# A change to a kernel

A Trainium2 kernel in Tile for eight cores. Each change is traced through the code before it is run; then its result is given, and at the end why.

## The inputs

From the reference program:

~~~python
kernel_name = 'mk_prb_d1_jaxref_r4_87b623'
~~~

The reference program's inputs, by name, type and shape, before any split over the cores:

~~~text
L0_attn_x: bfloat16 [16, 512, 256]
L0_attn_Wq: bfloat16 [256, 256]
L0_attn_bq: bfloat16 [256]
L0_attn_Wk: bfloat16 [256, 256]
L0_attn_bk: bfloat16 [256]
L0_attn_Wv: bfloat16 [256, 256]
L0_attn_bv: bfloat16 [256]
L0_attn_Wo: bfloat16 [256, 256]
L0_attn_bo: bfloat16 [256]
L0_ffn_gate_w: bfloat16 [8, 256]
L0_ffn_beta: bfloat16 [8]
L0_ffn_gate_proj_w: bfloat16 [8, 256, 512]
L0_ffn_up_proj_w: bfloat16 [8, 256, 512]
L0_ffn_down_proj_w: bfloat16 [8, 512, 256]
L0_ffn_shared_gate_w: bfloat16 [1, 256, 512]
L0_ffn_shared_up_w: bfloat16 [1, 256, 512]
L0_ffn_shared_down_w: bfloat16 [1, 512, 256]
~~~

## The kernel

This version passes the check below.

~~~python
import contextlib
import concourse.bass as bass
import concourse.tile as tile
from concourse.ap import dram_disjoint_views
from concourse import mybir
from concourse.libnrt import PhysicalAddress, get_dma_mask_from_physical, logical_to_physical_core_id
BF = mybir.dt.bfloat16
F32 = mybir.dt.float32
I32 = mybir.dt.int32
AF = mybir.ActivationFunctionType
OP = mybir.AluOpType
AX = mybir.AxisListType
PSUM = bass.MemoryType.PSUM
def input_shard_spec():
    return {"L0_attn_x": (("core_a", "core_b", "hbm"), None, None)}
def to_core0(tc, cc, sem, every, src, stores):
    for arm in tc.SwitchCoreId([mybir.EngineType.Pool, mybir.EngineType.SP], n=256):
        r = arm.logical % 8
        chip = [logical_to_physical_core_id(arm.logical - r + i, arm.node_id_4, trn_type="TRN2") for i in range(8)]
        masks = [get_dma_mask_from_physical(c, chip[0]) for c in chip]
        to = PhysicalAddress.from_phys(chip[0])
        cc.remote_dma(every[r], src, remote_sem=sem, pid=to.pnc, routing_id=to.rid, dma_engine_mask=masks[r])
        if r == 0:
            cc.wait_inc(sem, sum(bin(m).count("1") for m in masks), acquire=[each for _, each in stores])
            for dst, rows in stores:
                tc.nc.sync.dma_start(out=dst, in_=rows)
def kernel(tc, ins, outs):
    nc = tc.nc
    x = ins["L0_attn_x"]
    out = outs[0]
    NT = 8
    NSL = 23
    NS = 21
    PE_MASK, POOL_MASK = (0, 2), (5, 6)
    TANH = 12
    RL_MIN, RL_MAX = 1e-30, 1e20
    U32 = mybir.dt.uint32
    with (
        tc.tile_pool(name="const", bufs=1) as cp,
        tc.tile_pool(name="wt", bufs=1) as wp,
        tc.tile_pool(name="act", bufs=1) as ap_,
        tc.tile_pool(name="work", bufs=3) as work,
        tc.tile_pool(name="big", bufs=3) as big,
        tc.tile_pool(name="pb", bufs=8, space=PSUM) as pb,
    ):
        every = ap_.tile([128, 8 * NT * 256], BF, name="every")
        xs = every[:, 0:2048].rearrange("p (j d) -> p j d", d=256)
        xT = every[:, 2048:4096].rearrange("p (k t) -> p k t", k=2)
        xnT = every[:, 4096:6144].rearrange("p (k t) -> p k t", k=2)
        xrow = every[:, 6144:10304].bitcast(F32).rearrange("p (j k w) -> p j k w", k=2, w=130)
        xv = x[:, :, :].rearrange("b (j p) d -> p (b j) d", p=128)
        for h in range(4):
            (nc.sync if h % 2 == 0 else nc.scalar).dma_start(out=xs[:, 2 * h:2 * h + 2, :], in_=xv[:, 2 * h:2 * h + 2, :])
        gwn = cp.tile([8, 256], BF, name="gwn")
        nc.sync.dma_start(out=gwn[:], in_=ins["L0_ffn_gate_w"][:, :])
        wn, bcol = {}, {}
        for n, b in (("Wk", "bk"), ("Wq", "bq"), ("Wv", "bv"), ("Wo", None)):
            o = 10304 + 512 * len(wn)
            wn[n] = every[:, o:o + 512].rearrange("p (c i) -> p c i", c=2)
            nc.sync.dma_start(out=wn[n][:], in_=ins["L0_attn_" + n][:, :].rearrange("(c p) i -> p c i", p=128))
            if b:
                bcol[b] = cp.tile([128, 2], BF, name=b)
                nc.sync.dma_start(out=bcol[b][:], in_=ins["L0_attn_" + b][:].rearrange("(c p) -> p c", p=128))
            if n == "Wk":
                betab = cp.tile([1, 8], BF, name="betab")
                nc.sync.dma_start(out=betab[:], in_=ins["L0_ffn_beta"][:].rearrange("(o d) -> o d", o=1))
        bor = cp.tile([1, 256], BF, name="bor")
        nc.sync.dma_start(out=bor[:], in_=ins["L0_attn_bo"][:].rearrange("(o d) -> o d", o=1))
        xg = nc.dram_tensor("xg_buf", [NSL * 128, 130], F32)
        yb = nc.dram_tensor("y_buf", [2048, 256], BF)
        wall = wp.tile([128, 9, 3072], BF, name="wall", tag="wall")
        def expert_weights(e):
            g_ = ins["L0_ffn_shared_gate_w"][0] if e == 8 else ins["L0_ffn_gate_proj_w"][e]
            u_ = ins["L0_ffn_shared_up_w"][0] if e == 8 else ins["L0_ffn_up_proj_w"][e]
            d_ = ins["L0_ffn_shared_down_w"][0] if e == 8 else ins["L0_ffn_down_proj_w"][e]
            nc.sync.dma_start(out=wall[:, e, 0:1024].rearrange("p (k m) -> p k m", k=2), in_=g_.rearrange("(k p) m -> p k m", p=128))
            nc.sync.dma_start(out=wall[:, e, 1024:2048].rearrange("p (k m) -> p k m", k=2), in_=u_.rearrange("(k p) m -> p k m", p=128))
            nc.sync.dma_start(out=wall[:, e, 2048:3072].rearrange("p (k m) -> p k m", k=4), in_=d_.rearrange("(k p) m -> p k m", p=128))
        def scatter(group, **kw):
            i = nc.gpsimd.indirect_dma_start(**kw).ins
            tc.declare_no_dep(i, group=group, reason="scatters of a group write distinct rows")
            tc.add_to_no_dep_group(group, i)
        ENG = mybir.EngineType
        stack = contextlib.ExitStack()
        start = contextlib.ExitStack()
        start.enter_context(tc.manual_schedule(engines={ENG.PE, ENG.Activation, ENG.DVE, ENG.Pool}))
        epst = cp.tile([128, 1], F32, name="epst")
        nc.vector.memset(epst[:], 1e-5)
        warm = cp.tile([128, 1], F32, name="warm")
        nc.scalar.activation(out=warm[:], in_=epst[:], func=AF.Sqrt)
        ident = cp.tile([128, 128], BF, name="ident")
        nc.gpsimd.memset(ident[:], 0.0)
        nc.gpsimd.affine_select(out=ident[:], in_=ident[:], pattern=[[-1, 128]], compare_op=OP.not_equal,
                                fill=1.0, base=0, channel_multiplier=1)
        pidx = cp.tile([128, 1], I32, name="pidx")
        nc.gpsimd.iota(pidx[:], pattern=[[0, 1]], base=0, channel_multiplier=1)
        io8 = cp.tile([128, 8], I32, name="io8")
        nc.gpsimd.iota(io8[:], pattern=[[1, 8]], base=0, channel_multiplier=0)
        iosl = cp.tile([1, NSL], I32, name="iosl")
        nc.gpsimd.iota(iosl[:], pattern=[[1, NSL]], base=0, channel_multiplier=0)
        zt = cp.tile([128, 130], F32, name="zt")
        nc.gpsimd.memset(zt[:], 0.0)
        nc.gpsimd.memset(zt[:, 129:130].bitcast(I32), 1 << 20)
        nc.sync.dma_start(out=xg[:, :].rearrange("(i p) f -> p i f", p=128), in_=zt[:].unsqueeze(1).to_broadcast([128, NSL, 130]))
        for e in (8, 0, 1, 2, 3, 4, 5, 6, 7):
            expert_weights(e)
        ones = cp.tile([128, 128], BF, name="ones")
        nc.gpsimd.memset(ones[:], 1.0)
        tri = cp.tile([128, 128], BF, name="tri")
        nc.gpsimd.memset(tri[:], 1.0)
        nc.gpsimd.affine_select(out=tri[:], in_=tri[:], pattern=[[1, 128]], compare_op=OP.is_gt, fill=0.0, base=0, channel_multiplier=-1)
        nc.gpsimd.iota(xrow[:, :, :, 129].bitcast(I32), pattern=[[256, NT], [1, 2]], base=0, channel_multiplier=2)
        onesf = cp.tile([128, 8], F32, name="onesf")
        nc.gpsimd.memset(onesf[:], 1.0)
        zrow = cp.tile([1, 128], BF, name="zrow")
        nc.gpsimd.memset(zrow[:], 0.0)
        win = cp.tile([128, 256], BF, name="win")
        nc.gpsimd.memset(win[:], 1.0)
        nc.gpsimd.affine_select(out=win[:, 0:128], in_=win[:, 0:128], pattern=[[1, 128]], compare_op=OP.is_ge, fill=0.0, base=0, channel_multiplier=-1)
        nc.gpsimd.affine_select(out=win[:, 128:256], in_=win[:, 128:256], pattern=[[-1, 128]], compare_op=OP.is_ge, fill=0.0, base=0, channel_multiplier=1)
        wneg = cp.tile([128, 2, 256], BF, name="wneg")
        nc.gpsimd.tensor_scalar(out=wneg[:], in0=win[:].unsqueeze(1).to_broadcast([128, 2, 256]), scalar1=-1.0, scalar2=1e30, op0=OP.add, op1=OP.mult)
        v1 = ap_.tile([128, NT, 16, 17], BF, name="v1")
        nc.gpsimd.memset(v1[:, :, :, 16:17], 1.0)
        bit = cp.tile([128, 1], I32, name="bit")
        nc.vector.tensor_single_scalar(out=bit[:], in_=pidx[:], scalar=16, op=OP.bitwise_and)
        iof = cp.tile([128, 8], F32, name="iof")
        nc.vector.tensor_copy(out=iof[:], in_=io8[:])
        bitf = cp.tile([128, 1], F32, name="bitf")
        nc.vector.tensor_copy(out=bitf[:], in_=bit[:])
        io128 = cp.tile([128, 8], F32, name="io128")
        nc.vector.tensor_scalar(out=io128[:], in0=iof[:], scalar1=128.0, scalar2=None, op0=OP.mult)
        msk = cp.tile([128, 2], F32, name="msk")
        nc.vector.tensor_scalar(out=msk[:, 1:2], in0=bitf[:], scalar1=0.25 / 16.0, scalar2=None, op0=OP.mult)
        nc.vector.tensor_scalar(out=msk[:, 0:1], in0=bitf[:], scalar1=-0.25 / 16.0, scalar2=0.25, op0=OP.mult, op1=OP.add)
        ioslf = cp.tile([1, NSL], F32, name="ioslf")
        nc.vector.tensor_copy(out=ioslf[:], in_=iosl[:])
        mv = cp.tile([128, NT, 2], F32, name="mv")
        rstd = cp.tile([128, NT], F32, name="rstd")
        nmr = cp.tile([128, NT], F32, name="nmr")
        xn = xrow[:, :, 0, 0:128].bitcast(BF)
        wT = {}
        def transposed(src, dst, hh, evac):
            ps = pb.tile([128, 2, 512], BF, name="pst", tag="b")
            for k in range(2):
                for jj in range(4):
                    nc.tensor.transpose(out=ps[:, k, jj * 128:(jj + 1) * 128], in_=src[:, hh * 4 + jj, k * 128:(k + 1) * 128], identity=ident[:])
            if evac == 0:
                nc.scalar.activation(out=dst[:, :, hh * 512:(hh + 1) * 512], in_=ps[:], func=AF.Copy)
            else:
                nc.vector.tensor_copy(out=dst[:, :, hh * 512:(hh + 1) * 512], in_=ps[:])
        def wtrans(n):
            ps = pb.tile([128, 2, 256], BF, name="psw", tag="b")
            for k in range(2):
                for c in range(2):
                    nc.tensor.transpose(out=ps[:, k, c * 128:(c + 1) * 128], in_=wn[n][:, c, k * 128:(k + 1) * 128], identity=ident[:])
            wT[n] = wp.tile([128, 2, 256], BF, name="T" + n)
            if n != "Wv":
                nc.scalar.activation(out=wT[n][:], in_=ps[:], func=AF.Copy)
            else:
                nc.vector.tensor_copy(out=wT[n][:], in_=ps[:])
        def normalised(j, scalar):
            if scalar:
                nc.scalar.activation(out=xn[:, j, :], in_=xs[:, j, :], func=AF.Identity, bias=nmr[:, j:j + 1], scale=rstd[:, j:j + 1])
            else:
                nc.vector.tensor_scalar(out=xn[:, j, :], in0=xs[:, j, :], scalar1=mv[:, j, 0:1], scalar2=rstd[:, j:j + 1],
                                        op0=OP.subtract, op1=OP.mult)
        psl = pb.tile([128, NT, 8], F32, name="psl", tag="b")
        def logits(hh):
            for j in range(4 * hh, 4 * hh + 4):
                for k in range(2):
                    nc.tensor.matmul(psl[:, j, :], lhsT=xT[:, k, j * 128:(j + 1) * 128], rhs=gwT[:, k, :], start=(k == 0), stop=(k == 1))
        transposed(xs, xT, 0, 0)
        transposed(xs, xT, 1, 0)
        psg = pb.tile([128, 2, 8], BF, name="psg", tag="b")
        for k in range(2):
            nc.tensor.transpose(out=psg[:, k, :], in_=gwn[:, k * 128:(k + 1) * 128], identity=ident[0:8, 0:8])
        gwT = cp.tile([128, 2, 8], BF, name="gwT")
        nc.scalar.activation(out=gwT[:], in_=psg[:], func=AF.Copy)
        for j in range(NT):
            st = work.tile([128, 6], F32, name="st")
            nc.vector.bn_stats(out=st[:], in_=xs[:, j, :])
            nc.vector.bn_aggr(out=mv[:, j, :], in_=st[:])
        nc.scalar.activation(out=rstd[:], in_=mv[:, :, 1], func=AF.Sqrt, bias=epst[:], scale=1.0)
        nc.vector.reciprocal(out=rstd[:], in_=rstd[:])
        nc.vector.scalar_tensor_tensor(out=nmr[:], in0=mv[:, :, 0], scalar=-1.0, in1=rstd[:], op0=OP.mult, op1=OP.mult)
        pss = pb.tile([128, 2, 8], F32, name="pss", tag="b")
        for k in range(2):
            nc.tensor.matmul(pss[:, 0, :], lhsT=ones[:], rhs=gwT[:, k, :], start=(k == 0), stop=(k == 1))
        nc.tensor.matmul(pss[:, 1, :], lhsT=ones[0:1, :], rhs=betab[:], start=True, stop=True)
        gsum = cp.tile([128, 2, 8], F32, name="gsum")
        nc.scalar.activation(out=gsum[:], in_=pss[:], func=AF.Copy)
        logits(0)
        logits(1)
        for j in range(4):
            normalised(j, True)
        wtrans("Wk")
        wtrans("Wq")
        transposed(xn, xnT, 0, 0)
        nc.scalar.activation(out=warm[:], in_=epst[:], func=AF.Tanh)
        for j in range(4):
            nc.gpsimd.tensor_copy(out=xrow[:, j, 1, 0:128], in_=xrow[:, j, 0, 0:128])
        bqm = cp.tile([128, 2, 2], F32, name="bqm")
        for c in range(2):
            nc.gpsimd.tensor_scalar(out=bqm[:, c, :], in0=msk[:], scalar1=bcol["bq"][:, c:c + 1], scalar2=None, op0=OP.mult)
        bkf = cp.tile([128, 2], F32, name="bkf")
        nc.gpsimd.tensor_copy(out=bkf[:], in_=bcol["bk"][:])
        lg = cp.tile([128, NT, 8], F32, name="lg")
        nc.vector.tensor_tensor(out=lg[:], in0=gsum[:, 0, :].unsqueeze(1).to_broadcast([128, NT, 8]),
                                in1=mv[:, :, 0:1].to_broadcast([128, NT, 8]), op=OP.mult)
        nc.vector.tensor_tensor(out=lg[:], in0=psl[:], in1=lg[:], op=OP.subtract)
        nc.vector.tensor_tensor(out=lg[:], in0=lg[:], in1=rstd[:].unsqueeze(2).to_broadcast([128, NT, 8]), op=OP.mult)
        lb = cp.tile([128, NT, 8], F32, name="lb")
        nc.vector.tensor_tensor(out=lb[:], in0=lg[:], in1=gsum[:, 1, :].unsqueeze(1).to_broadcast([128, NT, 8]), op=OP.add)
        m8 = cp.tile([128, NT, 8], F32, name="m8")
        ix = cp.tile([128, NT, 8], U32, name="ix")
        for j in range(NT):
            nc.vector.max(out=m8[:, j, :], in_=lb[:, j, :])
        for j in range(NT):
            nc.vector.max_index(out=ix[:, j, :], in_max=m8[:, j, :], in_values=lb[:, j, :])
        ixf = cp.tile([128, NT, 2], F32, name="ixf")
        nc.vector.tensor_copy(out=ixf[:], in_=ix[:, :, 0:2])
        oh = cp.tile([128, NT, 2, 8], F32, name="oh")
        nc.vector.tensor_tensor(out=oh[:], in0=iof[:].unsqueeze(1).unsqueeze(1).to_broadcast([128, NT, 2, 8]),
                                in1=ixf[:].unsqueeze(3).to_broadcast([128, NT, 2, 8]), op=OP.is_equal)
        mask = cp.tile([128, NT, 8], BF, name="mask")
        nc.vector.tensor_tensor(out=mask[:], in0=oh[:, :, 0, :], in1=oh[:, :, 1, :], op=OP.add)
        ptot = pb.tile([128, 8], F32, name="ptot", tag="b")
        pf = pb.tile([128, NT, 8], F32, name="pf", tag="b")
        for j in range(NT):
            nc.tensor.matmul(ptot[:], lhsT=ones[:], rhs=mask[:, j, :], start=(j == 0), stop=(j == NT - 1))
        nc.tensor.matmul(pf[:], lhsT=tri[:], rhs=mask[:], start=True, stop=False)
        for d in range(1, NT):
            nc.tensor.matmul(pf[:, d:NT, :], lhsT=ones[:], rhs=mask[:, 0:NT - d, :], start=False, stop=False, skip_group_check=True)
        nc.tensor.matmul(pf[:], lhsT=zrow[:], rhs=mask[0:1], start=False, stop=True)
        tmp = cp.tile([128, NT, 2, 8], F32, name="tmp")
        nc.vector.tensor_tensor(out=tmp[:], in0=oh[:], in1=lg[:].unsqueeze(2).to_broadcast([128, NT, 2, 8]), op=OP.mult)
        lsel = cp.tile([128, NT, 2], F32, name="lsel")
        nc.vector.reduce_sum(out=lsel[:], in_=tmp[:], axis=AX.X)
        nc.scalar.activation(out=lsel[:], in_=lsel[:], func=AF.Tanh, scale=0.5)
        normalised(4, False)
        normalised(5, False)
        gt = cp.tile([128, 8, 8], F32, name="gt")
        nc.vector.tensor_tensor(out=gt[:], in0=ptot[:].unsqueeze(2).to_broadcast([128, 8, 8]), in1=io128[:].unsqueeze(1).to_broadcast([128, 8, 8]), op=OP.is_gt)
        ntl = cp.tile([128, 8], F32, name="ntl")
        nc.vector.reduce_sum(out=ntl[:], in_=gt[:], axis=AX.X)
        nc.vector.tensor_scalar(out=ntl[:], in0=ntl[:], scalar1=1.0, scalar2=None, op0=OP.max)
        cum = cp.tile([128, 8], F32, name="cum")
        rls = cp.tile([128, NT, 16], F32, name="rls")
        nc.vector.tensor_tensor_scan(out=cum[:], data0=onesf[:], data1=ntl[:], initial=0.0, op0=OP.mult, op1=OP.add)
        base = cp.tile([128, 8], F32, name="base")
        nc.vector.tensor_tensor(out=base[:], in0=cum[:], in1=ntl[:], op=OP.subtract)
        slot = cp.tile([128, NT, 8], F32, name="slot")
        nc.vector.scalar_tensor_tensor(out=slot[:], in0=base[:].unsqueeze(1).to_broadcast([128, NT, 8]), scalar=128.0, in1=pf[:], op0=OP.mult, op1=OP.add)
        tmq = cp.tile([128, NT, 2, 8], F32, name="tmq")
        nc.vector.tensor_tensor(out=tmq[:], in0=oh[:], in1=slot[:].unsqueeze(2).to_broadcast([128, NT, 2, 8]), op=OP.mult)
        posf = cp.tile([128, NT, 2], F32, name="posf")
        nc.vector.reduce_sum(out=posf[:], in_=tmq[:], axis=AX.X)
        posi = cp.tile([128, NT, 2], I32, name="posi")
        nc.vector.tensor_copy(out=posi[:], in_=posf[:])
        nc.vector.tensor_scalar(out=xrow[:, :, :, 128], in0=lsel[:], scalar1=0.25, scalar2=0.25, op0=OP.mult, op1=OP.add)
        normalised(6, False)
        normalised(7, False)
        for j in range(NT):
            if j >= 4:
                nc.gpsimd.tensor_copy(out=xrow[:, j, 1, 0:128], in_=xrow[:, j, 0, 0:128])
            for k in range(2):
                scatter("xg", out=xg[:, :], out_offset=bass.IndirectOffsetOnAxis(ap=posi[:, j, k:k + 1].bitcast(U32), axis=0),
                        in_=xrow[:, j, k, :], in_offset=None)
        ge = cp.tile([1, NSL, 7], F32, name="ge")
        nc.vector.tensor_tensor(out=ge[:], in0=ioslf[:].unsqueeze(2).to_broadcast([1, NSL, 7]), in1=cum[0:1, 0:7].unsqueeze(1).to_broadcast([1, NSL, 7]), op=OP.is_ge)
        eidf = cp.tile([1, NSL], F32, name="eidf")
        nc.vector.reduce_sum(out=eidf[:], in_=ge[:], axis=AX.X)
        eid = cp.tile([1, NSL], I32, name="eid")
        nc.vector.tensor_copy(out=eid[:], in_=eidf[:])
        start.close()
        stack.enter_context(tc.manual_schedule(engines={ENG.PE}))
        xgt = ap_.tile([128, NSL, 130], F32, name="xgt", tag="xgt")
        xgr = xg[:, :].rearrange("(i p) f -> p i f", p=128)
        for i0, i1 in ((0, 2), (2, 5), (5, 11), (11, 17), (17, NSL)):
            nc.sync.dma_start(out=xgt[:, i0:i1, :], in_=xgr[:, i0:i1, :])
        kT = ap_.tile([128, 2, 1024], BF, name="kT")
        qz = ap_.tile([128, 2, 2, 2, 512], BF, name="qz")
        def half():
            return pb.tile([128, 256], F32, name="half", tag="b")[:]
        def qk(s, c):
            w = slice(s * 512, (s + 1) * 512)
            ps = pb.tile([128, 512], F32, name="psk", tag="b")
            for k in range(2):
                nc.tensor.matmul(ps[:], lhsT=wT["Wk"][:, k, c * 128:(c + 1) * 128], rhs=xnT[:, k, w], start=(k == 0), stop=(k == 1))
            nc.vector.tensor_scalar(out=kT[:, c, w], in0=ps[:], scalar1=bkf[:, c:c + 1], scalar2=None, op0=OP.add)
            ps = pb.tile([128, 512], F32, name="psq", tag="b")
            for k in range(2):
                nc.tensor.matmul(ps[:], lhsT=wT["Wq"][:, k, c * 128:(c + 1) * 128], rhs=xnT[:, k, w], start=(k == 0), stop=(k == 1))
            nc.vector.tensor_scalar(out=qz[:, c, s, 0, :], in0=ps[:], scalar1=msk[:, 0:1], scalar2=bqm[:, c, 0:1],
                                    op0=OP.mult, op1=OP.add)
            nc.scalar.activation(out=qz[:, c, s, 1, :], in_=ps[:], func=AF.Identity, bias=bqm[:, c, 1:2], scale=msk[:, 1:2])
        def vproj(j):
            ps = half()
            for k in range(2):
                nc.tensor.matmul(ps, lhsT=xnT[:, k, j * 128:(j + 1) * 128], rhs=wT["Wv"][:, k, :], start=(k == 0), stop=(k == 1))
            nc.vector.tensor_copy(out=v1[:, j, :, 0:16], in_=ps.rearrange("p (h d) -> p h d", h=16))
        acc = ap_.tile([128, NT, 256], F32, name="acc")
        bvb = cp.tile([128, 2, 128], BF, name="bvb")
        nc.gpsimd.tensor_copy(out=bvb[:], in_=bcol["bv"][:].unsqueeze(2).to_broadcast([128, 2, 128]))
        def run(gen):
            for _ in gen:
                pass
        def weave(main, nmain, fill, nfill):
            q = done = 0
            for _ in main:
                q += 1
                while done * nmain < q * nfill and next(fill, self_) is not self_:
                    done += 1
            run(fill)
        self_ = object()
        xsums, evbs = {}, {}
        def bias_sum(s):
            psn = pb.tile([128, 2], F32, name="psn", tag="b")
            for c in range(2):
                for jj in range(4):
                    nc.tensor.matmul(psn[:, c:c + 1], lhsT=xn[:, s * 4 + jj, c * 128:(c + 1) * 128], rhs=ones[:, 0:1], start=(jj == 0), stop=(jj == 3))
            xsums[s] = work.tile([128, 2], BF, name="xsum")
            nc.vector.tensor_copy(out=xsums[s][:], in_=psn[:])
        def bias_value(s):
            psv = pb.tile([128, 2], F32, name="psvs", tag="b")
            for c in range(2):
                for k in range(2):
                    nc.tensor.matmul(psv[:, c:c + 1], lhsT=wT["Wv"][:, k, c * 128:(c + 1) * 128], rhs=xsums[s][:, k:k + 1], start=(k == 0), stop=(k == 1))
            ev_ = work.tile([128, 2], F32, name="ev")
            nc.vector.scalar_tensor_tensor(out=ev_[:], in0=bcol["bv"][:], scalar=512.0, in1=psv[:], op0=OP.mult, op1=OP.add)
            evbs[s] = work.tile([128, 2, 128], BF, name="evb")
            nc.vector.tensor_scalar(out=evbs[s][:], in0=ev_[:].unsqueeze(2).to_broadcast([128, 2, 128]), scalar1=1e-9, scalar2=None, op0=OP.mult)
        def bias_row(s):
            psx = half()
            nc.tensor.matmul(psx, lhsT=ones[0:1, :], rhs=bor[:], start=True, stop=False)
            for k in range(2):
                nc.tensor.matmul(psx, lhsT=bvb[:, k, :], rhs=wT["Wo"][:, k, :], start=False, stop=False)
                nc.tensor.matmul(psx, lhsT=evbs[s][:, k, :], rhs=wT["Wo"][:, k, :], start=False, stop=(k == 1))
            nc.vector.tensor_tensor(out=acc[:, s * 4:s * 4 + 4, :], in0=psx.unsqueeze(1).to_broadcast([128, 4, 256]), in1=xs[:, s * 4:s * 4 + 4, :], op=OP.add)
        ao = ap_.tile([128, NT, 256], BF, name="ao")
        Ps = {}
        ctxs, cTs = {}, {}
        def scores(j, c):
            s, kt = divmod(j, 4)
            nq = 256 if kt < 3 else 128
            if c == 0:
                Ps[j] = big.tile([128, 2, 4, 2, 256], BF, name="Pc")
            Pc = Ps[j]
            pss4 = []
            for b in range(4):
                pss4.append(pb.tile([128, 2, 256], F32, name="pssc", tag="b"))
                if j in PE_MASK:
                    nc.tensor.matmul(pss4[b][:, :, 0:nq], lhsT=ident[:], rhs=wneg[:, :, 0:nq], start=True, stop=False)
            for b in range(4):
                ps = pss4[b]
                nc.tensor.matmul(ps[:, :, 0:nq], lhsT=kT[32 * b:32 * b + 32, c, j * 128:(j + 1) * 128],
                                 rhs=qz[32 * b:32 * b + 32, c, s, :, kt * 128:kt * 128 + nq], start=j not in PE_MASK, stop=True)
                nc.scalar.activation(out=Pc[:, c, b, :, 0:nq], in_=ps[:, :, 0:nq], func=AF.Exp)
                if j in PE_MASK:
                    pass
                elif j in POOL_MASK:
                    Pd = Pc[:, c, b, :, 0:128]
                    nc.gpsimd.affine_select(out=Pd, in_=Pd, pattern=[[0, 2], [1, 128]], compare_op=OP.is_ge, fill=0.0, base=0, channel_multiplier=-1)
                    if kt < 3:
                        Pd = Pc[:, c, b, :, 128:256]
                        nc.gpsimd.affine_select(out=Pd, in_=Pd, pattern=[[0, 2], [-1, 128]], compare_op=OP.is_ge, fill=0.0, base=0, channel_multiplier=1)
                elif b % 2 == 1:
                    Pt = Pc[:, c, b - 1:b + 1, :, 0:nq].rearrange("p a b q -> p (a b) q")
                    nc.vector.tensor_tensor(out=Pt, in0=Pt, in1=win[:, 0:nq].unsqueeze(1).to_broadcast([128, 4, nq]), op=OP.mult)
        def values(j, rl):
            kt = j % 4
            Pp, Pc = Ps.get(j - 1), Ps[j]
            psa = pb.tile([128, 16, 17], F32, name="psa", tag="b")[:]
            for h in range(16):
                c, b, par = h // 8, (h % 8) // 2, h % 2
                if kt > 0:
                    nc.tensor.matmul(psa[:, h, :], lhsT=Pp[:, c, b, par, 128:256], rhs=v1[:, j - 1, h, :], start=True, stop=False)
                nc.tensor.matmul(psa[:, h, :], lhsT=Pc[:, c, b, par, 0:128], rhs=v1[:, j, h, :], start=(kt == 0), stop=True)
                if h % 4 == 3 and h < 15:
                    yield
            nc.vector.reciprocal(out=rl, in_=psa[:, :, 16])
            ctxs[j] = work.tile([128, 16, 16], BF, name="ctx")
            nc.vector.tensor_tensor(out=ctxs[j][:], in0=psa[:, :, 0:16], in1=rl.unsqueeze(2).to_broadcast([128, 16, 16]), op=OP.mult)
            yield
        def flag_rare():
            good = cp.tile([128, 128], BF, name="good")
            low = cp.tile([128, 128], F32, name="low")
            rl = rls[:].rearrange("p j h -> p (j h)")
            nc.vector.tensor_scalar(out=low[:], in0=rl, scalar1=RL_MIN, scalar2=None, op0=OP.is_gt)
            nc.vector.scalar_tensor_tensor(out=good[:], in0=rl, scalar=RL_MAX, in1=low[:], op0=OP.is_lt, op1=OP.mult)
            psr = pb.tile([1, 128], F32, name="psr", tag="b")
            nc.tensor.matmul(psr[:], lhsT=ones[:, 0:1], rhs=good[:], start=True, stop=True)
            fl = cp.tile([1, 4], F32, name="fl")
            nc.vector.reduce_sum(out=fl[:, 0:1], in_=psr[:], axis=AX.X)
            nc.vector.tensor_scalar(out=fl[:, 1:2], in0=fl[:, 0:1], scalar1=128.0 * 128.0, scalar2=None, op0=OP.is_lt)
            nc.vector.scalar_tensor_tensor(out=fl[:, 2:3], in0=cum[0:1, 7:8], scalar=float(NS), in1=fl[:, 1:2], op0=OP.is_gt, op1=OP.add)
            fli = cp.tile([1, 1], I32, name="fli")
            nc.vector.tensor_copy(out=fli[:], in_=fl[:, 2:3])
            return fli
        def guarded(j):
            s, kt = divmod(j, 4)
            k0 = 0 if kt else 128
            Ps[j - 1] = Ps[j] = big.tile([128, 2, 4, 2, 256], BF, name="Pc")
            for c in range(2):
                for b in range(4):
                    ps = pb.tile([128, 2, 256], F32, name="pssc", tag="b")
                    for par in range(2):
                        nc.tensor.matmul(ps[:, par, k0:256], lhsT=qz[32 * b:32 * b + 32, c, s, par, kt * 128:kt * 128 + 128],
                                         rhs=kT[32 * b:32 * b + 32, c, j * 128 - 128 + k0:j * 128 + 128], start=True, stop=True)
                    sf = work.tile([128, 2, 256], F32, name="sf", bufs=1)
                    nc.scalar.activation(out=sf[:, :, k0:256], in_=ps[:, :, k0:256], func=AF.Copy)
                    nc.gpsimd.affine_select(out=sf[:, :, 128:256], in_=sf[:, :, 128:256], pattern=[[0, 2], [-1, 128]], compare_op=OP.is_ge,
                                            fill=-10000.0, base=0, channel_multiplier=1)
                    if kt:
                        nc.gpsimd.affine_select(out=sf[:, :, 0:128], in_=sf[:, :, 0:128], pattern=[[0, 2], [1, 128]], compare_op=OP.is_ge,
                                                fill=-10000.0, base=0, channel_multiplier=-1)
                    mx = work.tile([128, 2], F32, name="mx")
                    nc.vector.reduce_max(out=mx[:], in_=sf[:, :, k0:256], axis=AX.X)
                    nc.vector.tensor_tensor(out=sf[:, :, k0:256], in0=sf[:, :, k0:256], in1=mx[:].unsqueeze(2).to_broadcast([128, 2, 256 - k0]), op=OP.subtract)
                    pq = work.tile([128, 2, 256], BF, name="pq", bufs=1)
                    nc.scalar.activation(out=pq[:, :, k0:256], in_=sf[:, :, k0:256], func=AF.Exp)
                    pst = pb.tile([128, 2, 256], BF, name="psgt", tag="b")
                    for par in range(2):
                        nc.tensor.transpose(out=pst[:, par, 0:128], in_=pq[:, par, 128:256], identity=ident[:])
                        if kt:
                            nc.tensor.transpose(out=pst[:, par, 128:256], in_=pq[:, par, 0:128], identity=ident[:])
                    nc.vector.tensor_copy(out=Ps[j][:, c, b, :, 0:256 - k0], in_=pst[:, :, 0:256 - k0])
            run(values(j, rls[:, j, :]))
            ctxt(j)
            oproj(j)
        def ctxt(j):
            pst = pb.tile([128, 2, 128], BF, name="psct", tag="b")[:]
            cf = ctxs.pop(j)[:].rearrange("p h d -> p (h d)")
            for k in range(2):
                nc.tensor.transpose(out=pst[:, k, :], in_=cf[:, k * 128:(k + 1) * 128], identity=ident[:])
            cTs[j] = work.tile([128, 2, 128], BF, name="ctxT")
            nc.vector.tensor_copy(out=cTs[j][:], in_=pst)
        def oproj(j):
            cT = cTs.pop(j)
            pso = half()
            for k in range(2):
                nc.tensor.matmul(pso, lhsT=cT[:, k, :], rhs=wT["Wo"][:, k, :], start=(k == 0), stop=(k == 1))
            nc.scalar.activation(out=ao[:, j, :], in_=pso, func=AF.Copy)
        shT = {}
        def shared_gu(s, m, tanh=False):
            if m == 0:
                shT[s] = big.tile([128, 4, 512], BF, name="hT", bufs=2)
            pp = []
            for gi in range(2):
                ps = pb.tile([128, 512], F32, name="psgu", tag="b")
                for k in range(2):
                    o = gi * 1024 + k * 512 + m * 128
                    nc.tensor.matmul(ps[:], lhsT=wall[:, 8, o:o + 128], rhs=xnT[:, k, s * 512:(s + 1) * 512], start=(k == 0), stop=(k == 1))
                    if gi + k < 2:
                        yield
                pp.append(ps)
            sg = work.tile([128, 512], BF, name="sg")
            if tanh:
                nc.scalar.activation(out=sg[:], in_=pp[0][:], func=AF.Tanh, scale=0.5)
                t1 = work.tile([128, 512], BF, name="et1")
                nc.vector.scalar_tensor_tensor(out=t1[:], in0=sg[:], scalar=1.0, in1=pp[0][:], op0=OP.add, op1=OP.mult)
                nc.vector.scalar_tensor_tensor(out=shT[s][:, m, :], in0=t1[:], scalar=0.5, in1=pp[1][:], op0=OP.mult, op1=OP.mult)
            else:
                nc.scalar.activation(out=sg[:], in_=pp[0][:], func=AF.Silu)
                nc.vector.tensor_tensor(out=shT[s][:, m, :], in0=sg[:], in1=pp[1][:], op=OP.mult)
            yield
        def shared_down(j):
            s, jj = divmod(j, 4)
            ps = half()
            for m in range(4):
                nc.tensor.matmul(ps, lhsT=shT[s][:, m, jj * 128:(jj + 1) * 128], rhs=wall[:, 8, 2048 + m * 256:2048 + (m + 1) * 256], start=(m == 0), stop=(m == 3))
            nc.vector.tensor_tensor(out=acc[:, j, :], in0=ps, in1=acc[:, j, :], op=OP.add)
        xgTs, hs, hTs = {}, {}, {}
        def gathered(i):
            pst = pb.tile([128, 2, 128], BF, name="psxg", tag="b")[:]
            xv_ = xgt[:, i, 0:128].bitcast(BF)
            for k in range(2):
                nc.tensor.transpose(out=pst[:, k, :], in_=xv_[:, k * 128:(k + 1) * 128], identity=ident[:])
            xgT = xgTs[i] = work.tile([128, 2, 128], BF, name="xgT")
            nc.vector.tensor_copy(out=xgT[:], in_=pst)
        def gate_up(i, e):
            xgT = xgTs.pop(i)
            pp = []
            for gi in range(2):
                ps = pb.tile([128, 512], F32, name="pseg", tag="b")
                for m in range(4):
                    for k in range(2):
                        o = gi * 1024 + k * 512 + m * 128
                        nc.tensor.matmul(ps[:, m * 128:(m + 1) * 128], lhsT=wall[:, 0:min(i + 1, 8), o:o + 128][:, bass.ds(e, 1), :].rearrange("p o m -> p (o m)"),
                                         rhs=xgT[:, k, :], start=(k == 0), stop=(k == 1))
                    if gi == 0 or m < 3:
                        yield
                pp.append(ps)
            sg = work.tile([128, 512], BF, name="esg")
            h = hTs[i] = work.tile([128, 512], BF, name="eh")
            if i < TANH:
                nc.scalar.activation(out=sg[:], in_=pp[0][:], func=AF.Tanh, scale=0.5)
                t1 = work.tile([128, 512], BF, name="et1")
                nc.vector.scalar_tensor_tensor(out=t1[:], in0=sg[:], scalar=1.0, in1=pp[0][:], op0=OP.add, op1=OP.mult)
                nc.vector.tensor_tensor(out=h[:], in0=t1[:], in1=pp[1][:], op=OP.mult)
            else:
                nc.scalar.activation(out=sg[:], in_=pp[0][:], func=AF.Silu)
                nc.vector.scalar_tensor_tensor(out=h[:], in0=sg[:], scalar=2.0, in1=pp[1][:], op0=OP.mult, op1=OP.mult)
            yield
        def down(i, e):
            hT = hTs.pop(i)
            pd = half()
            for m in range(4):
                o = 2048 + m * 256
                nc.tensor.matmul(pd, lhsT=hT[:, m * 128:(m + 1) * 128], rhs=wall[:, 0:min(i + 1, 8), o:o + 256][:, bass.ds(e, 1), :].rearrange("p o m -> p (o m)"), start=(m == 0), stop=(m == 3))
                if m < 3:
                    yield
            yt = work.tile([128, 256], BF, name="yt")
            nc.scalar.activation(out=yt[:], in_=pd, func=AF.Copy, scale=xgt[:, i, 128:129])
            scatter("yb", out=yb[:, :], out_offset=bass.IndirectOffsetOnAxis(ap=xgt[:, i, 129:130].bitcast(U32), axis=0),
                    in_=yt[:], in_offset=None, bounds_check=2047, oob_is_err=False)
            yield
        qk(0, 0)
        wtrans("Wv")
        qk(0, 1)
        scores(0, 0)
        transposed(xn, xnT, 1, 0)
        scores(0, 1)
        for j in range(4):
            vproj(j)
        wtrans("Wo")
        scores(1, 0)
        qk(1, 0)
        scores(1, 1)
        run(values(0, rls[:, 0, :]))
        qk(1, 1)
        scores(2, 0)
        for j in range(4, 8):
            vproj(j)
        ctxt(0)
        scores(2, 1)
        run(values(1, rls[:, 1, :]))
        oproj(0)
        scores(3, 0)
        bias_sum(0)
        bias_sum(1)
        ctxt(1)
        scores(3, 1)
        run(values(2, rls[:, 2, :]))
        oproj(1)
        bias_value(0)
        bias_value(1)
        scores(4, 0)
        ctxt(2)
        bias_row(0)
        scores(4, 1)
        run(values(3, rls[:, 3, :]))
        oproj(2)
        bias_row(1)
        evs = []
        for i0, i1 in [(i, i + 1) for i in range(7)] + [(7, NSL)]:
            evs.append(nc.values_load_multi_w_load_instructions(eid[:, i0:i1], engines=(ENG.PE,), min_val=0, max_val=i0,
                                                                skip_runtime_bounds_check_because="tile i is of one of the experts 0..i")[1])
        ev = [v for vs in evs for v in vs]
        def val(j):
            return values(j, rls[:, j, :])
        fill = (
            ((scores, 5, 0),),
            ((ctxt, 3),),
            ((scores, 5, 1),),
            ((val, 4), (oproj, 3)),
            ((scores, 6, 0),),
            ((ctxt, 4), (shared_gu, 0, 0, True)),
            ((scores, 6, 1),),
            ((val, 5), (oproj, 4)),
            ((scores, 7, 0),),
            ((ctxt, 5), (shared_gu, 0, 1, True)),
            ((scores, 7, 1),),
            ((val, 6), (oproj, 5)),
            ((ctxt, 6), (shared_gu, 0, 2)),
            ((val, 7), (oproj, 6)),
            ((ctxt, 7), (shared_gu, 0, 3)),
            ((shared_gu, 1, 0), (oproj, 7)),
            ((shared_gu, 1, 1),),
            ((shared_gu, 1, 2),),
            ((shared_gu, 1, 3),),
            ((shared_down, 1),),
            ((shared_down, 2),),
            ((shared_down, 3),),
        )
        parts = ((0, 1), (1, 2), (2, 4), (4, 6), (6, 8))
        stack2 = contextlib.ExitStack()
        gathered(0)
        gathered(1)
        quanta = {val: 4, shared_gu: 4}
        def filling(i, n):
            if i + 2 < n:
                gathered(i + 2)
                yield
            if n == NS and i < len(fill):
                for step in fill[i]:
                    g_ = step[0](*step[1:])
                    if g_ is None:
                        yield
                    else:
                        yield from g_
        LAG = 13
        def downs(i):
            return [t for t in (i - 2, i - 1) if t >= 0 and (t == i - 2 if i < LAG else t == i - 1 or i == LAG)]
        def experts(i, n):
            if i < n:
                yield from gate_up(i, ev[i])
            for t in downs(i):
                yield from down(t, ev[t])
        for i in range(NS + 1):
            nfill = (i + 2 < NS) + sum(quanta.get(step[0], 1) for step in (fill[i] if i < len(fill) else ()))
            weave(experts(i, NS), 8 * (i < NS) + 4 * len(downs(i)), filling(i, NS), nfill)
            if i == 15:
                flag = flag_rare()
            if i == NS - 2:
                comm = stack2.enter_context(tc.collective(replica_groups=[list(range(8))], shared_outs=[every[:]], sems=len(parts)))
                rare = nc.values_load(flag[:], min_val=0, max_val=2)
        with tc.If(rare != 0, preferred_fallthrough_block=False):
            gathered(NS)
            gathered(NS + 1)
            for i in range(NS, NSL):
                run(gate_up(i, ev[i]))
                run(down(i, ev[i]))
            for j in range(NT):
                guarded(j)
        ysb = ap_.tile([128, NSL * 130], F32, name="ysb", tag="xgt")[:, 0:NT * 256].bitcast(BF).rearrange("p (j k d) -> p j k d", k=2, d=256)
        yr = yb[:, :].rearrange("(j p k) d -> p j k d", p=128, k=2)
        for a, b in parts:
            nc.sync.dma_start(out=ysb[:, a:b], in_=yr[:, a:b])
        outb = ap_.tile([128, NT * 256], BF, name="outb")
        slots = every[:].rearrange("p (r j d) -> p r j d", r=8, d=256)
        ov = out[:, :, :].flatten().rearrange("(r j p d) -> j p r d", r=8, j=NT, p=128)
        def combine(cc, ch):
            a, b = parts[ch]
            ps = pb.tile([128, 2, 256], F32, name="psy", tag="b")[:, 0:b - a, :]
            ob = outb[:, a * 256:b * 256].rearrange("p (j d) -> p j d", d=256)
            with tc.high_priority():
                for k in range(3):
                    nc.tensor.matmul(ps, lhsT=ident[:], rhs=ao[:, a:b, :] if k == 0 else ysb[:, a:b, k - 1, :], start=(k == 0), stop=(k == 2))
                nc.vector.tensor_tensor(out=ob, in0=ps, in1=acc[:, a:b, :], op=OP.add)
            to_core0(tc, cc, cc.sems[ch], [slots[:, r, a:b, :] for r in range(8)], ob, [(ov[j], slots[:, :, j, :]) for j in range(a, b)])
        after = {0: (0,), 1: (4,), 2: (5,), 3: (6, 7)}
        for ch in range(len(parts)):
            if ch == 0:
                for j in after[0]:
                    shared_down(j)
            combine(comm, ch)
            if ch and ch in after:
                for j in after[ch]:
                    shared_down(j)
        stack2.close()
        stack.close()
~~~

## The check

Each version is built for the chip and then run in the instruction-level simulator with its race detector on. The run must end, and the outputs must be finite and agree with the reference within bounds. A version can fail by a data race, a semaphore race, a deadlock, NaN or inf, wrong values, a read of memory that it has not written, or a refusal by the build. The simulator fills memory that was never written with NaN and refuses most reads of bytes that still belong to an earlier tile. Tile gives a tile its slot at its first write; tiles of one tag take their slots in the order in which the code first writes them, while other ready work may be reordered; a deadlock over slots is found when the kernel is built.

## Change 1, to the kernel above

~~~diff
--- before.py
+++ after.py
@@ -616,18 +616,8 @@
             if i == NS - 2:
                 comm = stack2.enter_context(tc.collective(replica_groups=[list(range(8))], shared_outs=[every[:]], sems=len(parts)))
                 rare = nc.values_load(flag[:], min_val=0, max_val=2)
-        with tc.If(rare != 0, preferred_fallthrough_block=False):
-            gathered(NS)
-            gathered(NS + 1)
-            for i in range(NS, NSL):
-                run(gate_up(i, ev[i]))
-                run(down(i, ev[i]))
-            for j in range(NT):
-                guarded(j)
-        ysb = ap_.tile([128, NSL * 130], F32, name="ysb", tag="xgt")[:, 0:NT * 256].bitcast(BF).rearrange("p (j k d) -> p j k d", k=2, d=256)
+        ysb = xgt[:].rearrange("p i f -> p (i f)")[:, 0:NT * 256].bitcast(BF).rearrange("p (j k d) -> p j k d", k=2, d=256)
         yr = yb[:, :].rearrange("(j p k) d -> p j k d", p=128, k=2)
-        for a, b in parts:
-            nc.sync.dma_start(out=ysb[:, a:b], in_=yr[:, a:b])
         outb = ap_.tile([128, NT * 256], BF, name="outb")
         slots = every[:].rearrange("p (r j d) -> p r j d", r=8, d=256)
         ov = out[:, :, :].flatten().rearrange("(r j p d) -> j p r d", r=8, j=NT, p=128)
@@ -640,14 +630,28 @@
                     nc.tensor.matmul(ps, lhsT=ident[:], rhs=ao[:, a:b, :] if k == 0 else ysb[:, a:b, k - 1, :], start=(k == 0), stop=(k == 2))
                 nc.vector.tensor_tensor(out=ob, in0=ps, in1=acc[:, a:b, :], op=OP.add)
             to_core0(tc, cc, cc.sems[ch], [slots[:, r, a:b, :] for r in range(8)], ob, [(ov[j], slots[:, :, j, :]) for j in range(a, b)])
-        after = {0: (0,), 1: (4,), 2: (5,), 3: (6, 7)}
-        for ch in range(len(parts)):
-            if ch == 0:
-                for j in after[0]:
-                    shared_down(j)
-            combine(comm, ch)
-            if ch and ch in after:
-                for j in after[ch]:
-                    shared_down(j)
+        def tail():
+            for a, b in parts:
+                nc.sync.dma_start(out=ysb[:, a:b], in_=yr[:, a:b])
+            after = {0: (0,), 1: (4,), 2: (5,), 3: (6, 7)}
+            for ch in range(len(parts)):
+                if ch == 0:
+                    for j in after[0]:
+                        shared_down(j)
+                combine(comm, ch)
+                if ch and ch in after:
+                    for j in after[ch]:
+                        shared_down(j)
+        with tc.If(rare != 0, preferred_fallthrough_block=False) as rarely:
+            gathered(NS)
+            gathered(NS + 1)
+            for i in range(NS, NSL):
+                run(gate_up(i, ev[i]))
+                run(down(i, ev[i]))
+            for j in range(NT):
+                guarded(j)
+            tail()
+        with rarely.Else():
+            tail()
         stack2.close()
         stack.close()
~~~

### Trace

1. The diff, hunk by hunk.
 - Hunk 1a removes the plain `tc.If` block, which moves further down.
 - Hunk 1b turns `ysb` from a second tile of tag "xgt" in `ap_` into a view of the first: `xgt[:].rearrange("p i f -> p (i f)")[:, 0:NT * 256].bitcast(BF)`. It touches SBUF only.
 - Hunk 1c removes the five `ysb` loads at top level.
 - Hunk 2a wraps those loads, `after`, `shared_down` and `combine` in `tail()`. This touches PSUM tag "b", `acc`, `outb`, `every` and `comm.sems[0..4]`.
 - Hunk 2b traces `tail()` twice, at the end of the `If` body and in `rarely.Else()`.

2. The shape of `ysb`. `xgt` is [128, 23, 130] F32, so a flat row has 2990 elements. `0:NT * 256` takes 2048 of them, and the BF bitcast gives 4096. The rearrange needs 8*2*256 = 4096. Part (0,1) covers flat F32 columns 0 to 255, which are gather tiles 0 and 1 (tile 1 up to column 259, not quite whole). Part (6,8) covers columns 1536 to 2047, ending within tile 15 (1950 to 2079). Everything is inside the tile. There is no new tile, so no space grows.

3. Do the `ysb` loads overwrite `xgt` values still wanted? The readers are `gathered(i)`, `scale=xgt[:, i, 128:129]` in `down`, and the scatter's offset `xgt[:, i, 129:130]`. In the common path the last is i = 20, at flat columns 2600 to 2729, outside the overwritten range. Tiles 0 to 15 have readers up to `down(15, ...)`. Formerly the second tile waited for the release of the first; now the loads write bytes of a tile whose reads are recorded, so the write after read is an ordinary dependency. `declare_no_dep(i, group=group, ...)` waives only the scatters of one group against each other, and the loads are not added to that group. In the rare path `gathered(21)` and `gathered(22)` read columns 2730 to 2989, also beyond 2048. No stale read follows.

4. Is the data in `yb` complete before it is loaded? The loads read `yb` through `yr`, which the "yb" scatters write. The loads are not group members, so they depend on every scatter traced before them on the same path. In the `If` body, `down(21)` and `down(22)` scatter before `tail()` begins; in the `Else` no such scatters run, and `flag_rare` has put `cum[7] > 21` into `fl`, so tiles 21 and 22 are empty there. The Trainium skill's DMA page says that the same queue does not order a DMA that reads what an earlier one wrote and that the completion semaphore does; the dependency supplies that wait.

5. The `Else` placement. It must directly follow its `If`, and `with rarely.Else():` does, with `as rarely` naming the handle. `preferred_fallthrough_block=False` was there before. `rare` is loaded at i == NS - 2 = 19, well before the branch.

6. Which names enter the branches for their first write? `outb` is created outside, and its first write is now inside the `If` body, with another in the `Else`. It has bufs=1 under its own tag and no competitor for the slot, so the same address serves both branches. `ob` is written by `nc.vector.tensor_tensor` before `remote_dma` reads it in each branch, so no unwritten bytes are read. `acc` is complete from `bias_row` before the branch, and each branch adds `shared_down` for j = 0, 4, 5, 6, 7 exactly once at run time; j = 1, 2, 3 were done in `fill`. There is no double addition, because only one branch runs.

7. `ao`. In the rare branch `guarded(j)` rewrites `ao[:, j, :]` through `oproj` before `tail()` reads it. In the `Else` it holds the woven results from `oproj(0..7)`. Both are written in full.

8. PSUM slots. Each `shared_down` takes one `half`, each `combine` one `psy`; both have a reader on VectorE just after. Part (0,1) uses 256 columns of the bank and part (2,4) uses 512 F32 = one 2 KiB bank. With 8 buffers of tag "b" and every tile consumed inside its branch, no chain of waiting tiles closes. `shT[0]` and `shT[1]` stay live through both branches; tag "hT" has bufs=2 and nobody asks for a third.

9. The semaphores of the collective. `to_core0` is now traced twice per `ch`. At run time a core runs one copy, so it sends once on `cc.sems[ch]`, and core 0 waits once for the sum of the mask bits. Could core 0 take the rare branch while core 3 takes the other? Yes, since `flag` depends on each core's data; both copies send the same bytes shape, to the same `every[r]`, on the same semaphore, with the same mask. The count is the same, so mixed branches meet.

10. Could the second tracing of `cc.wait_inc` expect a doubled total? Already in the code before the change, `tc.SwitchCoreId(..., n=256)` traces 256 arms, of which 32 have `r == 0` and call `wait_inc` on one semaphore. Exclusive copies of one wait are thus already expressed, though an arm is not an `If`; the handling within an `If` is not printed. This stays an open risk of a builder refusal or a wrong count.

11. The shared buffer `every`. The collective is still opened at i = 19, outside the branch. Neither `guarded` nor `gate_up` reads `every`: they use `qz`, `kT`, `v1`, `wT`, `wall` and `xgT`. The last `xnT` reader is `shared_gu(1, 3)` at fill entry 18. Remote writes meet no new local reader, and `stack2.close()` still comes after both branches.

12. Cross-core deadlock. Core 0's wait for part `ch` sits on SP, where the `ysb` loads are also issued. In `tail()` all five loads are written before any wait, and a sender's part `ch` needs only its own loads. Even if a load fell behind an earlier wait, that wait needs only an earlier part. No cycle appears.

13. Weighing. The riskiest new access is the load into `xgt` bytes through `ysb`; it is closed by the recorded reads in `down` and by the group waiver covering scatters only. The remaining doubt is collective traffic and a 256-arm switch inside a data-dependent branch, where the printed lines show no fault. The forecast is that the version passes, with refusal by the build as the main alternative.

Verdict before the run: it passes the check (chance of passing: 66 in 100).

### Result

The version passed the check.

## Why change 1 passed

A near version deadlocked:

~~~text
concourse.bass_interp.DeadlockException: Deadlock detected!
Tile ysb_2197 (needed by I-3938, InstDMACopy from kernel.py::635) is waiting for a slot of tag 'xgt' of pool 'act' (bufs=1); all of that tag's slots are held by xgt_467.
If the tiles on a line above must be live at the same time, raise bufs= for their tag or give some of them another tag.
Core 0, ins I-3951, InstMatmult from kernel.py::630 deadlocked waiting for instruction I-3938, InstDMACopy from kernel.py::635 to complete in instruction I-3951
Core 0, ins I-3952, InstMatmult from kernel.py::630 deadlocked waiting for instruction I-3938, InstDMACopy from kernel.py::635 to complete in instruction I-3952
[cut]
~~~

From that version to this one:

~~~diff
--- before.py
+++ after.py
@@ -617,5 +617,5 @@
                 comm = stack2.enter_context(tc.collective(replica_groups=[list(range(8))], shared_outs=[every[:]], sems=len(parts)))
                 rare = nc.values_load(flag[:], min_val=0, max_val=2)
-        ysb = ap_.tile([128, NSL * 130], F32, name="ysb", tag="xgt")[:, 0:NT * 256].bitcast(BF).rearrange("p (j k d) -> p j k d", k=2, d=256)
+        ysb = xgt[:].rearrange("p i f -> p (i f)")[:, 0:NT * 256].bitcast(BF).rearrange("p (j k d) -> p j k d", k=2, d=256)
         yr = yb[:, :].rearrange("(j p k) d -> p j k d", p=128, k=2)
         outb = ap_.tile([128, NT * 256], BF, name="outb")
~~~

The place most likely to break is the storage behind `ysb` once the loads stand inside the two arms. The near version kept `ysb = ap_.tile(..., tag="xgt")`, in a pool with `bufs=1`. Its message names the pair: `ysb_2197`, needed by the DMA I-3938, waits for a slot of tag 'xgt' that `xgt_467` holds.

In the passing kernel before the change, the same two tiles shared the slot. There the loads, and so the first write of `ysb`, came after the `If`, when every reader of `xgt` had been traced and its release could precede them. With `tail()` in the arms, the first write falls inside an `If` that Tile schedules as a unit. Likely the release of `xgt`, written outside and read by `gathered` and `down` within, cannot come before that write. The message names the holder, not the place of the release.

`ysb = xgt[:].rearrange(...)` asks for no slot, so that wait cannot arise. What remains is overwriting `xgt` bytes after their readers, which the tracked dependencies order.

The rule on slots comes from the message; the release's place is inference. The near version failed in the build and gave no program. The pass settles nothing about the chip.

The trace in hindsight. Steps 2 and 3 carry the pass: 4096 BF elements fit in 2990 F32 columns, and the loads wait for tracked readers. Step 2's "no new tile" names the saving fact, but no step saw that a second tile would deadlock inside an arm.

False: step 7, "woven results from `oproj(0..7)`": `oproj(0)` to `oproj(2)` run before the weave; `fill` holds 3 to 7. Step 9, "core 0 waits once", is right in number but leaves out the place: here `cc.wait_inc` executes nothing; the wait falls to the stores on SP that read the `acquire=` slots, and in parts such as (2, 4) both stores need the same count.

Step 10's doubt rested on unprinted lines. It is settled: exclusive arms may announce their own totals, and these are equal. The build accepted it.

To carry over. When the first write of a tile moves into an `If` arm, check whether its tag's only slot is held by a tile written outside and read inside that arm; a view of the older tile needs no slot, but its bytes must then be past their last reader.
